# A change to a kernel

A Trainium2 kernel in raw Bass. Each change is traced through the code before it is run; then its result is given, and at the end why.

## The kernel

This version passes the check below.

~~~python
from contextlib import ExitStack
import concourse.bass as bass
from concourse import mybir
F32 = mybir.dt.float32
F32R = mybir.dt.float32r
F16 = mybir.dt.float16
I32 = mybir.dt.int32
U32 = mybir.dt.uint32
ALU = mybir.AluOpType
ACT = mybir.ActivationFunctionType
P = 128
ONEHOT = 10
RING = 4
MAX_ROUND = 4
LOW_BITS = 12
BLOCKS = 4
def plan(table_rows):
    nt = len(table_rows)
    least = min(table_rows)
    small = [f for f in range(nt) if table_rows[f] == least]
    first = ONEHOT - 7
    onehot = sorted(small[-7:] + small[:first])
    runs = []
    for n in range(nt + 1):
        if n - 1 in onehot:
            continue
        if runs and runs[-1][-1] == n - 1 and len(runs[-1]) < MAX_ROUND:
            runs[-1].append(n)
        else:
            runs.append([n])
    return onehot, runs[1:] + runs[:1]
def pair_weight_pieces(nv, half, per_chunk):
    def triu(n, m):
        return n * nv - n * (n + 1) // 2 + m - n - 1
    pieces = []
    for m in range(nv - 1):
        pieces.append((triu(m, m + 1), min(half, nv - 1 - m), m // per_chunk, m % per_chunk * half, 1))
    for n in range(half):
        pieces.append((triu(n, nv - half + n), 1, (nv - 1) // per_chunk, (nv - 1) % per_chunk * half + n, 1))
        m = nv - half + n
        while m < nv - 1:
            cnt = min(nv - 1 - m, per_chunk - m % per_chunk)
            pieces.append((triu(n, m + 1), cnt, m // per_chunk, m % per_chunk * half + n + nv - m - 1, half - 1))
            m += cnt
    return pieces
def dlrm_tower(nc, r_dense, ids, tables, W1, b1, W2, b2, W3, out):
    B, NT = ids.shape
    D = r_dense.shape[1]
    F1, F2 = W1.shape[1], W2.shape[1]
    NV = NT + 1
    HALF = (NV - 1) // 2
    PAIRS = NV * HALF
    TILES = B // P
    UNITS = TILES // 2
    END = UNITS - 1
    Q = 2 * P
    NJ, NI = 4, P // 4
    PER = NI // BLOCKS
    F1C, F2C = F1 // P, F2 // P
    PC = -(-PAIRS // P)
    MC = NV // PC
    KP = MC * HALF
    K = ONEHOT
    LOOKS_FIRST = ((1, 0), (3, 2), (5, 4), (6, 7), (8,), (9,))
    LOOKS = ((0, 2), (4, 6), (7, 8), (9, 1), (3,), (5,))
    WHOLE = (1, 3, 5)
    IDS_PLACE = 7
    onehot, rounds = plan([t.shape[0] for t in tables])
    NR = len(rounds)
    flat = [n for r in rounds for n in r]
    place = {n: i for i, n in enumerate(flat)}
    dense_round = [r for r in range(NR) if 0 in rounds[r]][0]
    V = tables[onehot[0]].shape[0]
    CH = 8
    VP = V // CH
    VP16 = VP // 16 * 16
    assert VP * CH == V and VP <= P and V <= 2048 and D == P and F1C == 4 and F2C == 2 and K % 2 == 0
    assert NV % 2 == 1 and MC * PC == NV and KP <= P and 2 * PER * NV <= 512 and dense_round == NR - 1
    w1_pieces = pair_weight_pieces(NV, HALF, MC)
    STORED = 16 * NJ
    SHUFFLED = 16 * (PC + 1)
    WEIGHTS = 16 * (len(w1_pieces) + 5)
    dots = nc.dram_tensor("dots", (2, NV, NV, Q), F32, kind="Internal").ap()
    dots_last = nc.dram_tensor("dots_last", (2, NV, NV, P), F32, kind="Internal").ap()
    ids_rows = nc.dram_tensor("ids_rows", (UNITS, K, Q), F16, kind="Internal").ap()
    with ExitStack() as ctx:
        def sb(name, shape, dt):
            return ctx.enter_context(nc.sbuf_tensor(name, shape, dt))
        def psum(name, shape, dt):
            return ctx.enter_context(nc.psum_tensor(name, shape, dt))
        def sem(name):
            return ctx.enter_context(nc.semaphore(name))
        T = sb("T", [P, 3, P, NV], F32)
        tab_hi = sb("tab_hi", [P, K, CH, D], F32R)
        tab_lo = sb("tab_lo", [P, K, CH, D], F32R)
        hot = sb("hot", [P, 2, CH, Q], F32R)
        rows = sb("rows", [P, 2, len(flat), D], F32)
        gram = sb("gram", [P, 2, NV, Q // NJ], F32)
        pairs = sb("pairs", [P, 2, PC, Q], F32)
        dense = sb("dense", [P, 2, Q], F32)
        w1 = sb("w1", [P, PC + 1, F1], F32)
        w2 = sb("w2", [P, F1C, F2], F32)
        w3 = sb("w3", [P, F2], F32)
        bias1 = sb("bias1", [P, F1C], F32)
        bias2 = sb("bias2", [P, F2], F32)
        h1 = sb("h1", [P, F1C, Q], F32)
        y = sb("y", [P, TILES], F32)
        ids_all = sb("ids_all", [P, TILES, NT], I32)
        ids_first = sb("ids_first", [P, NT], I32)
        ids_near = sb("ids_near", [P, 2, K, Q], F16)
        ident = sb("ident", [P, P], F32)
        minus_row = sb("minus_row", [P, 1], F32)
        spare = T[:, 2].rearrange("p q n -> p (q n)")
        ids_hot = spare[:, 2 * CH * D:2 * CH * D + K * (TILES - 1) + P]
        ident_half = spare[0:K, 5 * CH * D // 2:5 * CH * D // 2 + P * K // 2].bitcast(F16).rearrange("p (k o) -> p k o", k=K)
        ids_t = rows[:, 1, IDS_PLACE:].rearrange("p n d -> p (n d)").bitcast(F16)[0:K, 0:B]
        def table_at(region, first):
            return region[:, first:first + CH * D].rearrange("p (c d) -> p c d", c=CH)
        gram_flat = gram[:].rearrange("p s n q -> p (s n q)")
        raw_slots = [table_at(spare, 0), table_at(spare, CH * D), table_at(gram_flat, 2 * CH * D)]
        whole_raw = [table_at(w1[:].rearrange("p c f -> p (c f)"), 0), table_at(pairs[:].rearrange("p a c q -> p (a c q)"), 0),
                     table_at(h1[:].rearrange("p f q -> p (f q)"), 0)]
        in_turn = [k for k in range(K) if k not in WHOLE]
        raw = [whole_raw[WHOLE.index(k)] if k in WHOLE else raw_slots[in_turn.index(k) % 3] for k in range(K)]
        top = [table_at(gram_flat, 0), table_at(gram_flat, CH * D),
               table_at(w2[:].rearrange("p c f -> p (c f)"), 0)]
        look_ps = psum("look_ps", [P, RING, 512], F32)
        gram_ps = psum("gram_ps", [P, 2, 512], F32)
        mlp_ps = psum("mlp_ps", [P, 2, 2, Q], F32)
        ids_first_landed = sem("ids_first_landed")
        ids_landed = sem("ids_landed")
        dense_landed = [sem(f"dense_landed{l}") for l in range(2)]
        rows_landed = [[sem(f"rows_landed{l}_{r}") for r in range(NR)] for l in range(2)]
        ids_rows_stored = sem("ids_rows_stored")
        ids_near_landed = [sem(f"ids_near_landed{i}") for i in range(2)]
        raw_landed = [sem(f"raw_landed{k}") for k in range(K)]
        weights_landed = sem("weights_landed")
        dots_stored = sem("dots_stored")
        shuffled = [sem(f"shuffled{i}") for i in range(2)]
        dots_last_stored = [sem(f"dots_last_stored{l}") for l in range(2)]
        shuffled_last = [[sem(f"shuffled_last{l}_{c}") for c in range(PC)] for l in range(2)]
        stored = sem("stored")
        ident_zero = sem("ident_zero")
        ident_ready = sem("ident_ready")
        ident_half_ready = sem("ident_half_ready")
        minus_row_ready = sem("minus_row_ready")
        ids_hot_ready = sem("ids_hot_ready")
        ids_turned = sem("ids_turned")
        ids_t_ready = sem("ids_t_ready")
        ids_spread = sem("ids_spread")
        ids_relative = sem("ids_relative")
        top_ready = sem("top_ready")
        hi_ready = sem("hi_ready")
        lo_ready = sem("lo_ready")
        hot_ready = sem("hot_ready")
        hot_looked = sem("hot_looked")
        turned = sem("turned")
        look_free = sem("look_free")
        dense_ready = sem("dense_ready")
        gram_done = sem("gram_done")
        gram_free = sem("gram_free")
        l1_done = sem("l1_done")
        h1_ready = sem("h1_ready")
        l2_done = sem("l2_done")
        biased = sem("biased")
        y_ready = sem("y_ready")
        ids_v = ids.rearrange("(p t) f -> p t f", p=P)
        dense_v = r_dense.rearrange("(p t) d -> p t d", p=P)
        def second(u):
            return 1 + u % 2
        def T_tile(u, l):
            return T[:, l * second(u)]
        def T_unit(u):
            return T[:, 0:second(u) + 1:second(u)]
        def looks(u):
            return LOOKS if u else LOOKS_FIRST
        looked_first = [k for g in LOOKS_FIRST for k in g]
        looked = [k for g in LOOKS for k in g]
        def look_count(u, k):
            return K * u + (looked if u else looked_first).index(k) + 1
        def split_count(k):
            return looked.index(k) + 1
        def first_half(u):
            return [("turn", u, 1, 0), ("turn", u, 1, 1), ("look", u + 1, 0), ("turn", u, 1, 2), ("look", u + 1, 1),
                    ("turn", u, 1, 3), ("turn", u, 1, 4), ("look", u + 1, 2)]
        def second_half(u):
            return [("turn", u + 1, 0, 0), ("turn", u + 1, 0, 1), ("look", u + 1, 3), ("turn", u + 1, 0, 2),
                    ("turn", u + 1, 0, 3), ("look", u + 1, 4), ("turn", u + 1, 0, 4), ("look", u + 1, 5)]
        START = [("look", 0, 0), ("look", 0, 1), ("turn", 0, 0, 0), ("look", 0, 2), ("turn", 0, 0, 1),
                 ("look", 0, 3), ("turn", 0, 0, 2), ("look", 0, 4), ("turn", 0, 0, 3), ("turn", 0, 0, 4),
                 ("look", 0, 5)]
        order = list(START)
        for u in range(END):
            order += first_half(u) + second_half(u)
        order += [("turn", END, 1, r) for r in range(NR)]
        use_of = {key: i for i, key in enumerate(order)}
        assert NR == 5 and K == 10 and len(use_of) == len(order) == UNITS * (len(LOOKS) + 2 * NR)
        def bank_of(key):
            return use_of[key] % RING
        def spread_bank(j):
            return [mlp_ps[:, 1].rearrange("p f q -> p (f q)"), gram_ps[:, 0], gram_ps[:, 1],
                    mlp_ps[:, 0].rearrange("p f q -> p (f q)"), look_ps[:, 3]][j]
        def ids_bank(g):
            return [mlp_ps[:, 1].rearrange("p f q -> p (f q)"), gram_ps[:, 0], gram_ps[:, 1],
                    mlp_ps[:, 0].rearrange("p f q -> p (f q)")][g]
        def l1_order(u):
            return (2, 3, 0, 1) if u == END - 1 else (0, 1, 2, 3)
        def last_l1(l, f):
            if l == 0:
                return look_ps[:, f // 2, f % 2 * P:(f % 2 + 1) * P]
            return [mlp_ps[:, 0, 0], mlp_ps[:, 1, 0], gram_ps[:, 0], gram_ps[:, 1]][f][:, 0:P]
        def last_l2(l):
            return look_ps[:, 2 + l, 0:F2]
        def dots_store(rows_dram, j, first, end):
            at = 64 * (j // 2) + NV * (j % 2)
            return (rows_dram.rearrange("m n (j i) -> m n j i", j=NJ)[:, :, j],
                    gram[at:at + NV, j % 2, :, first:end])
        def pairs_load(rows_dram, c, dst):
            samples, step = rows_dram.shape[2], NV + 1
            count = min(MC, NV - 1 - MC * c)
            src = rows_dram.rearrange("m n s -> (m n s)")[(MC * c * step + 1) * samples:
                                                          ((MC * c + count) * step + 1) * samples]
            src = src.rearrange("(m x) -> m x", m=count)[:, 0:HALF * samples]
            return dst[0:count * HALF], src.rearrange("m (k s) -> m k s", k=HALF)
        def far_load(rows_dram, dst):
            first, step = (NV - HALF) * NV, NV + 1
            return (dst[KP - HALF:KP],
                    rows_dram.rearrange("m n s -> (m n) s")[first:first + (HALF - 1) * step + 1:step])
        def last_pairs(l, c):
            return pairs[0:KP, END % 2, c, l * P:(l + 1) * P]
        block = ctx.enter_context(nc.Block())
        @block.sync
        def _(sp):
            def load_raw(k):
                if k not in WHOLE and in_turn.index(k) >= 3:
                    sp.wait_ge(lo_ready, in_turn.index(k) - 2)
                src = tables[onehot[k]].rearrange("(p c) d -> p c d", c=CH)
                sp.dma_start(raw[k][0:VP16], src[0:VP16]).then_inc(raw_landed[k], 16)
                sp.dma_start(raw[k][VP16:VP], src[VP16:VP]).then_inc(raw_landed[k], 16)
            def load_dense(u, l):
                t = 2 * u + l
                if u > 0:
                    sp.wait_ge(turned, NR * (t - 1))
                sp.dma_start(rows[:, l, place[0], :], dense_v[:, t, :]).then_inc(dense_landed[l], 16)
            def load_ids_near(u):
                if u >= 2:
                    sp.wait_ge(hot_ready, K * (u - 1))
                sp.dma_start(ids_near[:, u % 2], ids_rows[u:u + 1].rearrange("u k q -> u (k q)")
                             .to_broadcast([P, K * Q])).then_inc(ids_near_landed[u % 2], 16)
            def load_pair_weights(c):
                for w_row, cnt, chunk, r, step in w1_pieces:
                    if chunk == c:
                        sp.dma_start(w1[r:r + step * (cnt - 1) + 1:step, c, :], W1[w_row:w_row + cnt, :]
                                     ).then_inc(weights_landed, 16)
            def load_small_weights():
                sp.dma_start(w1[:, PC, :], W1[PAIRS:PAIRS + D, :]).then_inc(weights_landed, 16)
                with nc.allow_non_contiguous_dma(reason="a few hundred words"):
                    sp.dma_start(bias1[:], b1.rearrange("(c p) -> p c", p=P)).then_inc(weights_landed, 16)
                sp.dma_start(w3[:], W3.rearrange("f o -> o f").to_broadcast([P, F2])).then_inc(weights_landed, 16)
                sp.dma_start(bias2[:], b2.rearrange("(o f) -> o f", o=1).to_broadcast([P, F2])).then_inc(weights_landed, 16)
            def shuffle(u):
                if u >= 2:
                    sp.wait_ge(shuffled[u % 2], SHUFFLED * (u // 2))
                sp.wait_ge(gram_free, 2 * BLOCKS * (u + 1))
                for j in range(NJ):
                    sp.dma_start(*dots_store(dots[u % 2], j, 0, 2 * NI)).then_inc(dots_stored, 16)
                if u >= 2:
                    sp.wait_ge(l1_done, 2 * (u - 1))
                sp.wait_ge(dots_stored, STORED * (u + 1))
                for c in range(PC):
                    sp.dma_start(*pairs_load(dots[u % 2], c, pairs[0:KP, u % 2, c])).then_inc(shuffled[u % 2], 16)
                sp.dma_start(*far_load(dots[u % 2], pairs[0:KP, u % 2, PC - 1])).then_inc(shuffled[u % 2], 16)
            def shuffle_last(l, groups, chunks):
                sp.wait_ge(gram_free, BLOCKS * (2 * END + l + 1))
                for j in groups:
                    sp.dma_start(*dots_store(dots_last[l], j, l * NI, (l + 1) * NI)).then_inc(dots_last_stored[l], 16)
                if l == 0:
                    sp.wait_ge(l1_done, 2 * (END - 1))
                sp.wait_ge(dots_last_stored[l], STORED)
                for c in chunks:
                    sp.dma_start(*pairs_load(dots_last[l], c, last_pairs(l, c))).then_inc(shuffled_last[l][c], 16)
                if l == 0:
                    sp.dma_start(*far_load(dots_last[l], last_pairs(l, PC - 1))).then_inc(shuffled_last[l][PC - 1], 16)
            sp.dma_start(ids_first[:], ids_v[:, 0, :]).then_inc(ids_first_landed, 16)
            sp.dma_start(ids_all[:], ids_v).then_inc(ids_landed, 16)
            for k in range(6):
                load_raw(k)
            load_dense(0, 0)
            load_raw(6)
            load_small_weights()
            load_raw(7)
            sp.wait_ge(ids_t_ready, UNITS)
            sp.dma_start(ids_rows.rearrange("u k q -> k u q"), ids_t.rearrange("k (u q) -> k u q", u=UNITS)
                         ).then_inc(ids_rows_stored, 16)
            load_raw(8)
            sp.wait_ge(ids_rows_stored, 16)
            load_ids_near(1)
            load_raw(9)
            load_dense(0, 1)
            load_pair_weights(2)
            for u in range(END):
                load_dense(u + 1, 0)
                if u + 2 < UNITS:
                    load_ids_near(u + 2)
                load_dense(u + 1, 1)
                if u == 0:
                    sp.wait_ge(lo_ready, split_count(WHOLE[0]))
                    load_pair_weights(0)
                    sp.wait_ge(lo_ready, split_count(WHOLE[1]))
                shuffle(u)
                if u == 0:
                    load_pair_weights(1)
                    sp.wait_ge(hi_ready, K)
                    sp.wait_ge(lo_ready, K)
                    sp.dma_start(w2[:], W2.rearrange("(c p) f -> p c f", p=P)).then_inc(weights_landed, 16)
            shuffle_last(0, range(NJ), range(PC))
            shuffle_last(1, range(NJ // 2), range(0, PC, 2))
            sp.wait_ge(y_ready, 2 * UNITS)
            sp.dma_start(out.rearrange("(p t) o -> p (t o)", p=P), y[:]).then_inc(stored, 16)
            sp.wait_ge(stored, 16)
        @block.gpsimd
        def _(pool):
            nc.gpsimd.memset(ident[:], 0.0).then_inc(ident_zero, 1)
            pool.wait_ge(ident_zero, 1)
            nc.gpsimd.affine_select(out=ident[:], in_=ident[:], compare_op=ALU.not_equal, fill=1.0, base=0,
                                    pattern=[[-1, P]], channel_multiplier=1).then_inc(ident_ready, 1)
            nc.gpsimd.iota(minus_row[:], pattern=[[0, 1]], base=0, channel_multiplier=-CH,
                           allow_small_or_imprecise_dtypes=True).then_inc(minus_row_ready, 1)
            def gather(t):
                if t == 0:
                    pool.wait_ge(ids_first_landed, 16)
                if t == 1:
                    pool.wait_ge(ids_landed, 16)
                index = ids_first if t == 0 else ids_all[:, t]
                for r in range(NR):
                    if t >= 2:
                        pool.wait_ge(turned, NR * (t - 2) + r + 1)
                    if t == 1 and r == 2:
                        pool.wait_ge(ids_rows_stored, 16)
                    for n in rounds[r]:
                        if n == 0:
                            continue
                        pool.indirect_dma_start(
                            rows[:, t % 2, place[n], :], None, tables[n - 1],
                            bass.IndirectOffsetOnAxis(ap=index[:, n - 1:n].bitcast(U32), axis=0),
                        ).then_inc(rows_landed[t % 2][r], 16)
            for t in range(TILES):
                gather(t)
        @block.vector
        def _(dve):
            def split(k):
                i = split_count(k) - 1
                lead = top[2 if k in WHOLE else i % 2]
                dve.wait_ge(raw_landed[k], 32)
                if k in WHOLE:
                    dve.wait_ge(hot_looked, look_count(0, k))
                    dve.wait_ge(hi_ready, i)
                    dve.wait_ge(lo_ready, i)
                elif i >= 2:
                    dve.wait_ge(hi_ready, i - 1)
                nc.vector.tensor_scalar(lead[:VP].bitcast(I32), raw[k][:VP].bitcast(I32), -(1 << LOW_BITS),
                                        None, ALU.bitwise_and).then_inc(top_ready, 1)
                dve.wait_ge(top_ready, i + 1)
                nc.vector.tensor_tensor(tab_lo[:VP, k], raw[k][:VP], lead[:VP], ALU.subtract).then_inc(lo_ready, 1)
            def compare(u, at):
                k = (looked if u else looked_first)[at]
                if u == 0:
                    dve.wait_ge(ids_relative, k // 2 * 2 + 2)
                else:
                    dve.wait_ge(ids_relative, K * (u + 1))
                if K * u + at >= 2:
                    dve.wait_ge(hot_looked, K * u + at - 1)
                for c in range(CH):
                    eq = nc.vector.tensor_scalar(hot[:VP, at % 2, c], ids_near[:VP, u % 2, k], float(c), None,
                                                 ALU.is_equal)
                eq.then_inc(hot_ready, 1)
            def dense_out(u, l):
                if u >= 2:
                    dve.wait_ge(l1_done, 2 * (u - 1))
                dve.wait_ge(look_free, use_of["turn", u, l, dense_round] + 1)
                if u == END:
                    dst = dense[:, u % 2, l * P:(l + 1) * P].rearrange("p (g s i) -> p g s i", g=2, s=2)
                else:
                    dst = dense[:, u % 2].rearrange("p (g s l i) -> p l g s i", g=2, s=2, l=2)[:, l]
                nc.vector.tensor_copy(dst, T_tile(u, l)[:, :, 0].rearrange("p (g i s) -> p g s i", g=2, s=2)
                                      ).then_inc(dense_ready, 1)
            def gram_out(u, l):
                if u == 0 and l == 0:
                    dve.wait_ge(hi_ready, len(in_turn))
                if u > 0 and l == 0:
                    dve.wait_ge(dots_stored, STORED * u)
                for b in range(BLOCKS):
                    dve.wait_ge(gram_done, BLOCKS * (2 * u + l) + b + 1)
                    first = l * NI + b * PER
                    nc.vector.tensor_copy(gram[:, :, :, first:first + PER],
                                          gram_ps[:, b % 2, 0:2 * PER * NV].rearrange("p (i s n) -> p s n i", s=2, n=NV)
                                          ).then_inc(gram_free, 1)
            def y_out(u):
                if u == 0:
                    dve.wait_ge(weights_landed, WEIGHTS)
                dve.wait_ge(l2_done, u + 1)
                sums = mlp_ps[:, 0]
                nc.vector.tensor_tensor(sums, sums, bias2[:].rearrange("p (l f) -> p l f", l=1).to_broadcast([P, 2, F2]),
                                        ALU.add).then_inc(biased, 1)
                dve.wait_ge(biased, u + 1)
                for l in range(2):
                    nc.vector.scalar_tensor_tensor(sums[:, l], sums[:, l], 0.0, w3[:], ALU.max, ALU.mult,
                                                   accum_out=y[:, 2 * u + l:2 * u + l + 1]).then_inc(y_ready, 1)
            def last_y_out(l):
                dve.wait_ge(l2_done, UNITS + l)
                nc.vector.tensor_tensor(last_l2(l), last_l2(l), bias2[:], ALU.add).then_inc(biased, 1)
                dve.wait_ge(biased, UNITS + l)
                nc.vector.scalar_tensor_tensor(last_l2(l), last_l2(l), 0.0, w3[:], ALU.max, ALU.mult,
                                               accum_out=y[:, 2 * END + l:2 * END + l + 1]).then_inc(y_ready, 1)
            nc.vector.memset(ids_hot[:, K * TILES:], 0.0).then_inc(ids_hot_ready, 1)
            dve.wait_ge(ident_ready, 1)
            nc.vector.tensor_copy(ident_half, ident[0:K, 0:K].rearrange("p (k o) -> p k o", o=1).to_broadcast([K, K, P])
                                  ).then_inc(ident_half_ready, 1)
            dve.wait_ge(ids_landed, 16)
            ids_hot_v = ids_hot[:, 0:K * TILES].rearrange("p (t k) -> p t k", k=K)
            nc.vector.tensor_copy(ids_hot_v[:, :, 0:1], ids_all[:, :, onehot[0]:onehot[0] + 1]).then_inc(ids_hot_ready, 1)
            nc.vector.tensor_copy(ids_hot_v[:, :, 1:3], ids_all[:, :, onehot[1]:onehot[2] + 1]).then_inc(ids_hot_ready, 1)
            nc.vector.tensor_copy(ids_hot_v[:, :, 3:], ids_all[:, :, onehot[3]:onehot[-1] + 1]).then_inc(ids_hot_ready, 1)
            compare(0, 0)
            split(looked_first[1])
            compare(0, 1)
            split(looked_first[3])
            compare(0, 2)
            compare(0, 3)
            split(looked_first[5])
            compare(0, 4)
            split(looked_first[6])
            compare(0, 5)
            for at in range(6, K):
                if at > 6:
                    split(looked_first[at])
                compare(0, at)
            compare(1, 0)
            dense_out(0, 0)
            compare(1, 1)
            for u in range(END):
                gram_out(u, 0)
                for at in range(2, 6):
                    compare(u + 1, at)
                if u > 1:
                    y_out(u - 2)
                dense_out(u, 1)
                if u == 0:
                    split(WHOLE[0])
                compare(u + 1, 6)
                if u > 0:
                    compare(u + 1, 7)
                gram_out(u, 1)
                if u == 0:
                    compare(u + 1, 7)
                    split(WHOLE[1])
                compare(u + 1, 8)
                if u == 0:
                    split(WHOLE[2])
                compare(u + 1, 9)
                if u + 2 < UNITS:
                    compare(u + 2, 0)
                dense_out(u + 1, 0)
                if u + 2 < UNITS:
                    compare(u + 2, 1)
            gram_out(END, 0)
            y_out(END - 2)
            dense_out(END, 1)
            gram_out(END, 1)
            y_out(END - 1)
            last_y_out(0)
            last_y_out(1)
        @block.scalar
        def _(act):
            def hi_out(k):
                i = split_count(k) - 1
                act.wait_ge(top_ready, i + 1)
                nc.scalar.copy(tab_hi[:VP, k], top[2 if k in WHOLE else i % 2][:VP]).then_inc(hi_ready, 1)
            def spread_out(j):
                act.wait_ge(ids_spread, j + 1)
                nc.scalar.activation(ids_near[:VP, 0, 2 * j:2 * j + 2], spread_bank(j)[:VP].rearrange(
                    "p (k q) -> p k q", k=2), ACT.Identity, bias=minus_row[:VP]).then_inc(ids_relative, 2)
            def make_relative(u):
                act.wait_ge(ids_near_landed[u % 2], 16 * ((u + 1) // 2))
                nc.scalar.activation(ids_near[:VP, u % 2], ids_near[:VP, u % 2], ACT.Identity,
                                     bias=minus_row[:VP]).then_inc(ids_relative, K)
            def look_out(u, g):
                if g == 0 and u > 0:
                    act.wait_ge(gram_done, BLOCKS * (2 * u - 1))
                ks = sorted(looks(u)[g])
                act.wait_ge(hot_looked, max(look_count(u, k) for k in ks))
                n0 = onehot[ks[0]] + 1
                src = look_ps[:, bank_of(("look", u, g))]
                if len(ks) == 1:
                    nc.scalar.copy(T_unit(u)[:, :, :, n0], src[:, 0:Q].rearrange("p (l q) -> p l q", l=2)
                                   ).then_inc(look_free, 1)
                else:
                    n1 = onehot[ks[1]] + 1
                    nc.scalar.copy(T_unit(u)[:, :, :, n0:n1 + 1:n1 - n0].rearrange("p l q n -> p n l q"),
                                   src.rearrange("p (n l q) -> p n l q", n=2, l=2)).then_inc(look_free, 1)
            def turn_out(u, l, r):
                n, cnt = rounds[r][0], len(rounds[r])
                act.wait_ge(turned, NR * (2 * u + l) + r + 1)
                if r == dense_round and u > 0:
                    act.wait_ge(dense_ready, 2 * u - 1 + l)
                nc.scalar.copy(T_tile(u, l)[:, :, n:n + cnt].rearrange("p q n -> p n q"),
                               look_ps[:, bank_of(("turn", u, l, r)), 0:cnt * P].rearrange("p (n q) -> p n q", n=cnt)
                               ).then_inc(look_free, 1)
            def h1_out(u, half):
                if u == 0 and half == 0:
                    act.wait_ge(weights_landed, WEIGHTS)
                act.wait_ge(l1_done, 2 * u + half + 1)
                if u > 0 and half == 0:
                    act.wait_ge(l2_done, u)
                for f in l1_order(u)[half * F1C // 2:(half + 1) * F1C // 2]:
                    by_sample = h1[:, f].rearrange("p (l g i s) -> p g s l i", l=2, g=2, s=2)
                    by_pair = mlp_ps[:, f // 2, f % 2].rearrange("p (g s l i) -> p g s l i", g=2, s=2, l=2)
                    for g in range(2):
                        relu = nc.scalar.activation(by_sample[:, g], by_pair[:, g], ACT.Relu, bias=bias1[:, f:f + 1])
                    relu.then_inc(h1_ready, 1)
            def last_h1_out(l):
                for step in range(F1C if l else F1C // 2):
                    act.wait_ge(l1_done, 2 * END + 2 * l + step + 1)
                    for f in ([step] if l else [2 * step, 2 * step + 1]):
                        nc.scalar.activation(h1[:, f, l * P:(l + 1) * P].rearrange("p (g i s) -> p g s i", g=2, s=2),
                                             last_l1(l, f).rearrange("p (g s i) -> p g s i", g=2, s=2),
                                             ACT.Relu, bias=bias1[:, f:f + 1]).then_inc(h1_ready, 1)
            def last_store(groups):
                act.wait_ge(gram_free, BLOCKS * TILES)
                for j in groups:
                    act.dma_start(*dots_store(dots_last[1], j, NI, 2 * NI)).then_inc(dots_last_stored[1], 16)
            def last_load(chunks):
                act.wait_ge(dots_last_stored[1], STORED)
                for c in chunks:
                    act.dma_start(*pairs_load(dots_last[1], c, last_pairs(1, c))).then_inc(shuffled_last[1][c], 16)
                act.dma_start(*far_load(dots_last[1], last_pairs(1, PC - 1))).then_inc(shuffled_last[1][PC - 1], 16)
            act.wait_ge(ids_turned, 1)
            nc.scalar.copy(ids_t[:, 0:Q], mlp_ps[0:K, 0, 0]).then_inc(ids_t_ready, 1)
            act.wait_ge(minus_row_ready, 1)
            for j in range(K // 2):
                spread_out(j)
            hi_out(0)
            look_out(0, 0)
            hi_out(2)
            for g in range(4):
                cnt = min(2, UNITS - 1 - 2 * g)
                act.wait_ge(ids_turned, g + 2)
                nc.scalar.copy(ids_t[:, (2 * g + 1) * Q:(2 * g + 1 + cnt) * Q], ids_bank(g)[0:K, 0:cnt * Q]
                               ).then_inc(ids_t_ready, cnt)
            look_out(0, 1)
            turn_out(0, 0, 0)
            hi_out(4)
            hi_out(6)
            look_out(0, 2)
            turn_out(0, 0, 1)
            hi_out(7)
            make_relative(1)
            hi_out(8)
            look_out(0, 3)
            turn_out(0, 0, 2)
            hi_out(9)
            look_out(0, 4)
            turn_out(0, 0, 3)
            turn_out(0, 0, 4)
            look_out(0, 5)
            for u in range(END):
                turn_out(u, 1, 0)
                turn_out(u, 1, 1)
                look_out(u + 1, 0)
                turn_out(u, 1, 2)
                look_out(u + 1, 1)
                turn_out(u, 1, 3)
                turn_out(u, 1, 4)
                if u == 0:
                    hi_out(WHOLE[0])
                look_out(u + 1, 2)
                turn_out(u + 1, 0, 0)
                if u > 0:
                    h1_out(u - 1, 0)
                    h1_out(u - 1, 1)
                if u + 2 < UNITS:
                    make_relative(u + 2)
                turn_out(u + 1, 0, 1)
                look_out(u + 1, 3)
                if u == 0:
                    hi_out(WHOLE[1])
                turn_out(u + 1, 0, 2)
                turn_out(u + 1, 0, 3)
                if u == 0:
                    hi_out(WHOLE[2])
                look_out(u + 1, 4)
                turn_out(u + 1, 0, 4)
                look_out(u + 1, 5)
            turn_out(END, 1, 0)
            turn_out(END, 1, 1)
            h1_out(END - 1, 0)
            turn_out(END, 1, 2)
            turn_out(END, 1, 3)
            h1_out(END - 1, 1)
            turn_out(END, 1, 4)
            last_store(range(NJ // 2, NJ))
            last_h1_out(0)
            last_load(range(1, PC, 2))
            last_h1_out(1)
        @block.tensor
        def _(pe):
            def take_bank(key):
                if use_of[key] >= RING:
                    pe.wait_ge(look_free, use_of[key] - RING + 1)
                return bank_of(key)
            def look(u, g):
                bank = take_bank(("look", u, g))
                for k in looks(u)[g]:
                    at, slot = sorted(looks(u)[g]).index(k), (look_count(u, k) - 1) % 2
                    dst = look_ps[:, bank, at * Q:(at + 1) * Q]
                    pe.wait_ge(hot_ready, look_count(u, k))
                    if u == 0 and k in WHOLE:
                        pe.wait_ge(raw_landed[k], 32)
                        for c in range(CH):
                            mm = pe.matmul(dst, raw[k][:VP, c], hot[:VP, slot, c].bitcast(F32),
                                           start=(c == 0), stop=(c == CH - 1))
                        mm.then_inc(hot_looked, 1)
                        continue
                    if u <= 1:
                        pe.wait_ge(hi_ready, split_count(k))
                        pe.wait_ge(lo_ready, split_count(k))
                    for c in range(CH):
                        for half, w in enumerate((tab_hi, tab_lo)):
                            mm = pe.matmul(dst, w[:VP, k, c], hot[:VP, slot, c],
                                           start=(c == 0 and half == 0), stop=(c == CH - 1 and half == 1))
                    mm.then_inc(hot_looked, 1)
            def turn(u, l, r):
                if r == dense_round:
                    pe.wait_ge(dense_landed[l], 16 * (u + 1))
                pe.wait_ge(rows_landed[l][r], 16 * (len(rounds[r]) - (r == dense_round)) * (u + 1))
                bank = take_bank(("turn", u, l, r))
                for i, n in enumerate(rounds[r]):
                    mm = pe.transpose(look_ps[:, bank, i * P:(i + 1) * P], rows[:, l, place[n], :], ident[:])
                mm.then_inc(turned, 1)
            def products(u, l, b):
                t = 2 * u + l
                if b == 0:
                    pe.wait_ge(look_free, use_of["turn", u, l, NR - 1] + 1)
                    if l == 0:
                        pe.wait_ge(look_free, use_of["look", u, len(looks(u)) - 1] + 1)
                if BLOCKS * t + b >= 2:
                    pe.wait_ge(gram_free, BLOCKS * t + b - 1)
                src = T_tile(u, l).rearrange("p (g i s) n -> p g i (s n)", g=2, s=2)
                for i in range(b * PER, (b + 1) * PER):
                    for g in range(2):
                        at = (i - b * PER) * 2 * NV
                        mm = pe.matmul(gram_ps[64 * g:64 * g + 2 * NV, b % 2, at:at + 2 * NV], src[:, g, i],
                                       src[:, g, i], start=True, stop=True)
                mm.then_inc(gram_done, 1)
            def layer1(u, first, end):
                for i in range(first, end):
                    f, c = l1_order(u)[i // (PC + 1)], i % (PC + 1)
                    if i == 0:
                        if u == 0:
                            pe.wait_ge(weights_landed, WEIGHTS)
                        pe.wait_ge(shuffled[u % 2], SHUFFLED * (u // 2 + 1))
                        pe.wait_ge(dense_ready, 2 * u + 2)
                    if u > 0 and c == 0 and f == 0:
                        pe.wait_ge(y_ready, 2 * u)
                    if u > 0 and c == 0 and f == 2:
                        pe.wait_ge(h1_ready, F1C * u)
                    kk = P if c == PC else KP
                    rhs = dense[:, u % 2] if c == PC else pairs[:kk, u % 2, c]
                    mm = pe.matmul(mlp_ps[:, f * 2 // F1C, f % 2], w1[:kk, c, f * P:(f + 1) * P], rhs,
                                   start=(c == 0), stop=(c == PC))
                    if c == PC and f % 2 == 1:
                        mm.then_inc(l1_done, 1)
            def layer2(u):
                pe.wait_ge(h1_ready, F1C * (u + 1))
                for l in range(2):
                    for c in range(F1C):
                        mm = pe.matmul(mlp_ps[:, 0, l], h1[:, c, l * P:(l + 1) * P], w2[:, c],
                                       start=(c == 0), stop=(c == F1C - 1))
                mm.then_inc(l2_done, 1)
            def last_layer1(l):
                def product(f, c, first):
                    if c == PC:
                        rhs, kk = dense[:, END % 2, l * P:(l + 1) * P], P
                    else:
                        pe.wait_ge(shuffled_last[l][c], 32 if c == PC - 1 else 16)
                        rhs, kk = pairs[:KP, END % 2, c, l * P:(l + 1) * P], KP
                    return pe.matmul(last_l1(l, f), w1[:kk, c, f * P:(f + 1) * P], rhs,
                                     start=(c == first), stop=(c == PC - 1))
                pe.wait_ge(dense_ready, 2 * END + l + 1)
                if l == 0:
                    for f in range(F1C):
                        for c in (PC, *range(PC)):
                            mm = product(f, c, PC)
                        if f % 2 == 1:
                            mm.then_inc(l1_done, 1)
                    return
                for f in range(F1C):
                    product(f, PC, PC)
                for c in range(PC):
                    for f in range(F1C):
                        mm = product(f, c, PC)
                        if c == PC - 1:
                            mm.then_inc(l1_done, 1)
            def last_layer2(l):
                for c in range(F1C):
                    pe.wait_ge(h1_ready, F1C * (END + l) + c + 1)
                    mm = pe.matmul(last_l2(l), h1[:, c, l * P:(l + 1) * P], w2[:, c],
                                   start=(c == 0), stop=(c == F1C - 1))
                mm.then_inc(l2_done, 1)
            def turn_ids(t, dst):
                return pe.transpose(dst, ids_hot[:, t * K:t * K + P], ident[:])
            pe.wait_ge(ident_ready, 1)
            pe.wait_ge(ids_hot_ready, 4)
            for t in range(2):
                mm = turn_ids(t, mlp_ps[:, 0, 0, t * P:(t + 1) * P])
            mm.then_inc(ids_turned, 1)
            pe.wait_ge(ident_half_ready, 1)
            pe.wait_ge(ids_t_ready, 1)
            for k in range(K):
                mm = pe.matmul(spread_bank(k // 2)[:, k % 2 * Q:(k % 2 + 1) * Q], ident_half[:, k], ids_t[:, 0:Q],
                               start=True, stop=True)
                if k % 2 == 1:
                    mm.then_inc(ids_spread, 1)
            look(0, 0)
            pe.wait_ge(ids_relative, K)
            for t in range(2, TILES):
                g, at = (t // 2 - 1) // 2, (t - 2) % 4
                mm = turn_ids(t, ids_bank(g)[:, at * P:(at + 1) * P])
                if at == 3 or t == TILES - 1:
                    mm.then_inc(ids_turned, 1)
            look(0, 1)
            turn(0, 0, 0)
            look(0, 2)
            turn(0, 0, 1)
            look(0, 3)
            turn(0, 0, 2)
            look(0, 4)
            turn(0, 0, 3)
            turn(0, 0, 4)
            look(0, 5)
            pe.wait_ge(ids_t_ready, UNITS)
            for u in range(END):
                turn(u, 1, 0)
                if u > 1:
                    layer2(u - 2)
                for b in range(BLOCKS):
                    products(u, 0, b)
                turn(u, 1, 1)
                look(u + 1, 0)
                turn(u, 1, 2)
                look(u + 1, 1)
                turn(u, 1, 3)
                turn(u, 1, 4)
                look(u + 1, 2)
                if u > 0:
                    layer1(u - 1, 0, 8)
                turn(u + 1, 0, 0)
                if u > 0:
                    layer1(u - 1, 8, 16)
                for b in range(BLOCKS):
                    products(u, 1, b)
                turn(u + 1, 0, 1)
                look(u + 1, 3)
                turn(u + 1, 0, 2)
                turn(u + 1, 0, 3)
                look(u + 1, 4)
                turn(u + 1, 0, 4)
                look(u + 1, 5)
            turn(END, 1, 0)
            layer2(END - 2)
            for b in range(BLOCKS):
                products(END, 0, b)
            turn(END, 1, 1)
            layer1(END - 1, 0, 8)
            turn(END, 1, 2)
            layer1(END - 1, 8, 12)
            turn(END, 1, 3)
            layer1(END - 1, 12, 16)
            turn(END, 1, 4)
            layer2(END - 1)
            for b in range(BLOCKS):
                products(END, 1, b)
            last_layer1(0)
            last_layer2(0)
            pe.wait_ge(y_ready, 2 * (UNITS - 1))
            pe.wait_ge(gram_free, BLOCKS * TILES)
            last_layer1(1)
            last_layer2(1)
_INS = ['r_dense', 'ids'] + [f'tbl_{i}' for i in range(26)] + ['W_top1', 'b_top1', 'W_top2', 'b_top2', 'W_top3']
def kernel(**inputs):
    import numpy as _np
    import concourse.bacc as _bacc
    from concourse import mybir as _mybir
    from concourse.bass_utils import run_bass_kernel_spmd as _run
    nc = _bacc.Bacc("TRN2", target_bir_lowering=False, num_devices=1)
    arrays, args = {}, []
    for name in _INS:
        a = _np.ascontiguousarray(inputs[name])
        arrays[f"in_{name}_dram"] = a
        args.append(nc.dram_tensor(f"in_{name}_dram", a.shape, _mybir.dt.from_np(a.dtype), kind="ExternalInput").ap())
    out = nc.dram_tensor("out_0_dram", (inputs['r_dense'].shape[0], 1), _mybir.dt.float32, kind="ExternalOutput").ap()
    dlrm_tower(nc, args[0], args[1], args[2:28], *args[28:33], out)
    r = _run(nc, [arrays], core_ids=[0])
    return r.results[0]["out_0_dram"]
~~~

## The check

Each version is built for the chip and then run in the instruction-level simulator with its race detector on. The run must end, and the outputs must be finite and agree with the reference within bounds. A version can fail by a data race, a semaphore race, a deadlock, NaN or inf, wrong values, a read of memory that it has not written, or a refusal by the build. The simulator fills memory that was never written with NaN and refuses most reads of bytes that still belong to an earlier tile.

## Change 1, to the kernel above

~~~diff
--- before.py
+++ after.py
@@ -244,7 +244,7 @@
                 sp.dma_start(rows[:, l, place[0], :], dense_v[:, t, :]).then_inc(dense_landed[l], 16)
             def load_ids_near(u):
                 if u >= 2:
-                    sp.wait_ge(hot_ready, K * (u - 1))
+                    sp.wait_ge(hot_ready, 2 * K * (u - 1))
                 sp.dma_start(ids_near[:, u % 2], ids_rows[u:u + 1].rearrange("u k q -> u (k q)")
                              .to_broadcast([P, K * Q])).then_inc(ids_near_landed[u % 2], 16)
             def load_pair_weights(c):
@@ -353,7 +353,7 @@
                 lead = top[2 if k in WHOLE else i % 2]
                 dve.wait_ge(raw_landed[k], 32)
                 if k in WHOLE:
-                    dve.wait_ge(hot_looked, look_count(0, k))
+                    dve.wait_ge(hot_looked, 2 * look_count(0, k))
                     dve.wait_ge(hi_ready, i)
                     dve.wait_ge(lo_ready, i)
                 elif i >= 2:
@@ -368,12 +368,13 @@
                     dve.wait_ge(ids_relative, k // 2 * 2 + 2)
                 else:
                     dve.wait_ge(ids_relative, K * (u + 1))
-                if K * u + at >= 2:
-                    dve.wait_ge(hot_looked, K * u + at - 1)
-                for c in range(CH):
-                    eq = nc.vector.tensor_scalar(hot[:VP, at % 2, c], ids_near[:VP, u % 2, k], float(c), None,
-                                                 ALU.is_equal)
-                eq.then_inc(hot_ready, 1)
+                for half in range(2):
+                    if K * u + at >= 2:
+                        dve.wait_ge(hot_looked, 2 * (K * u + at - 2) + half + 1)
+                    for c in range(half * CH // 2, (half + 1) * CH // 2):
+                        eq = nc.vector.tensor_scalar(hot[:VP, at % 2, c], ids_near[:VP, u % 2, k], float(c), None,
+                                                     ALU.is_equal)
+                    eq.then_inc(hot_ready, 1)
             def dense_out(u, l):
                 if u >= 2:
                     dve.wait_ge(l1_done, 2 * (u - 1))
@@ -488,7 +489,7 @@
                 if g == 0 and u > 0:
                     act.wait_ge(gram_done, BLOCKS * (2 * u - 1))
                 ks = sorted(looks(u)[g])
-                act.wait_ge(hot_looked, max(look_count(u, k) for k in ks))
+                act.wait_ge(hot_looked, 2 * max(look_count(u, k) for k in ks))
                 n0 = onehot[ks[0]] + 1
                 src = look_ps[:, bank_of(("look", u, g))]
                 if len(ks) == 1:
@@ -613,22 +614,24 @@
                 for k in looks(u)[g]:
                     at, slot = sorted(looks(u)[g]).index(k), (look_count(u, k) - 1) % 2
                     dst = look_ps[:, bank, at * Q:(at + 1) * Q]
-                    pe.wait_ge(hot_ready, look_count(u, k))
-                    if u == 0 and k in WHOLE:
+                    whole = u == 0 and k in WHOLE
+                    if whole:
                         pe.wait_ge(raw_landed[k], 32)
-                        for c in range(CH):
-                            mm = pe.matmul(dst, raw[k][:VP, c], hot[:VP, slot, c].bitcast(F32),
-                                           start=(c == 0), stop=(c == CH - 1))
-                        mm.then_inc(hot_looked, 1)
-                        continue
-                    if u <= 1:
+                    elif u <= 1:
                         pe.wait_ge(hi_ready, split_count(k))
                         pe.wait_ge(lo_ready, split_count(k))
                     for c in range(CH):
-                        for half, w in enumerate((tab_hi, tab_lo)):
-                            mm = pe.matmul(dst, w[:VP, k, c], hot[:VP, slot, c],
-                                           start=(c == 0 and half == 0), stop=(c == CH - 1 and half == 1))
-                    mm.then_inc(hot_looked, 1)
+                        if c % (CH // 2) == 0:
+                            pe.wait_ge(hot_ready, 2 * look_count(u, k) - 1 + c // (CH // 2))
+                        if whole:
+                            mm = pe.matmul(dst, raw[k][:VP, c], hot[:VP, slot, c].bitcast(F32),
+                                           start=(c == 0), stop=(c == CH - 1))
+                        else:
+                            for part, w in enumerate((tab_hi, tab_lo)):
+                                mm = pe.matmul(dst, w[:VP, k, c], hot[:VP, slot, c],
+                                               start=(c == 0 and part == 0), stop=(c == CH - 1 and part == 1))
+                        if c % (CH // 2) == CH // 2 - 1:
+                            mm.then_inc(hot_looked, 1)
             def turn(u, l, r):
                 if r == dense_round:
                     pe.wait_ge(dense_landed[l], 16 * (u + 1))
~~~

### Trace

1. The hunks in order.
   - `load_ids_near`: the `hot_ready` threshold becomes `2 * K * (u - 1)`. It touches `ids_near[:, u % 2]`.
   - `split`: for WHOLE tables the `hot_looked` threshold becomes `2 * look_count(0, k)`. It touches `top[2]` and the WHOLE `raw` regions.
   - `compare`: one run of 8 `is_equal` writes becomes two runs of 4, each with its own `hot_looked` wait and `hot_ready` increment. It touches `hot[:VP, at % 2, c]`.
   - `look_out`: the `hot_looked` threshold doubles. It touches `look_ps` and `T`.
   - `look`: the WHOLE and split paths share one loop. `hot_ready` is waited on at c = 0 and c = 4, `hot_looked` is incremented at c = 3 and c = 7, and the table waits now come before the `hot_ready` wait.

2. Users of the two semaphores. `hot_ready` is raised only in `compare` and waited on in `load_ids_near` and `look`. `hot_looked` is raised only in `look` and waited on in `split`, `compare` and `look_out`. All of these are in the diff, so no waiter keeps the old unit. Each semaphore has one raising engine, whose increments come in program order.

3. `load_ids_near`. Load u overwrites `ids_near[:, u % 2]`, last read by `compare(u-2, 0..9)`. The compares of units 0..u-2 number K(u-1) and each now adds 2, giving 2K(u-1). For u = 2 that is 20, reached at the second half of `compare(0, 9)`. For u = 7 it is 120, the second half of `compare(5, 9)`. `make_relative(u)` then follows `ids_near_landed`. The reuse is covered exactly.

4. Indices in `compare`. `half * CH // 2` gives 0 and 4, and the ends are 4 and 8, so c runs 0..3 and then 4..7. `eq` is the last write of each half. With n = K*u + at, half h raises `hot_ready` to 2n + h + 1. K is even, so `at % 2` equals n % 2.

5. Can half h of compare n overwrite data that look n-2 still needs?
   - Look m raises `hot_looked` to 2m+1 after c = 3 and to 2m+2 after c = 7. The wait is `2 * (K * u + at - 2) + half + 1`, that is 2(n-2) + h + 1.
   - n = 2: half 0 waits for 1, the first half of look 0; half 1 waits for 2, its second half.
   - n = 35: the waits are 67 and 68, the two halves of look 33, in the same slot 1.
   - n = 79: the waits are 155 and 156, the halves of look 77.
   - The increment sits on the matmul at c = 3, and for a split table on its `tab_lo` part, the last reader of that chunk. The Trainium skill's TensorE page states that matmuls start and complete in program order, so earlier chunk readers are finished too. The half being written is exactly the half released.

6. Does look n see its own chunks? The wait is `2 * look_count(u, k) - 1 + c // (CH // 2)`, and `look_count` is n + 1.
   - c = 0 waits for 2n+1; c = 4 waits for 2n+2.
   - First look, n = 0: 1 and 2. Middle, n = 33: 67 and 68. Last, n = 79: 159 and 160.
   - These match the values in step 4, and `slot` = n % 2. Nothing reads chunks 4..7 before the second wait. A weight load pulled ahead takes its stationary operand from `raw` or the tables, not from `hot`; those are waited on before the loop.

7. Are table waits lost in the merged paths? For `whole`, `raw_landed[k]` at 32 stands before the loop. Otherwise, for u <= 1, both `hi_ready` and `lo_ready` are waited on. For u = 1 a WHOLE table takes the `elif` branch, as the old code did. For u > 1 the tables were already acquired in unit 1. Every matmul keeps its operands, and `start` and `stop` fall on the same products. The renamed `part` also leaves no clash with another name. Dtypes agree: WHOLE uses raw F32 with the bitcast `hot`, and the split path uses F32R on both sides.

8. Is an increment in the middle of an accumulation group harmful? The c = 3 matmul has `stop` false and raises a semaphore. Nobody reads PSUM on that odd value: `look_out` waits for 2 × the largest count. For look (0, 0), ks = {0, 1}, the largest count is 2 and the wait is 4, the c = 7 increment of the second table. For (0, 4), table 8 alone has count 9 and waits for 18. The copy starts only after both groups end, so engines do not meet in one bank.

9. `split` of WHOLE tables. Table 1 is first in `LOOKS_FIRST`, count 1, and waits for 2. Table 3 has count 3 and waits for 6; table 5 has count 5 and waits for 10. Each value is the c = 7 increment of that table's look, so the fp32 reads of `raw[k]` have ended. `load_pair_weights` and later writers of those regions still wait on `lo_ready`, raised after it, directly or, for `h1_out`, through `weights_landed`.

10. Could PE reach a PSUM bank earlier than before? With half of `hot` ready it may begin up to four chunks sooner. `take_bank` precedes the loop and holds reuse until `look_free`. Bank 3 also held `spread_bank(4)`; its first look is (0, 2), use 3, with no `look_free` wait, but `pe.wait_ge(ids_relative, K)` after `look(0, 0)` stands before it. `look(0, 0)` uses bank 0, which no spread uses. That ordering never rested on `hot_ready`.

11. Is there a cycle? Half 0 of compare n needs half 0 of look n-2, half 1 needs half 1 of look n-2, and look n needs compare n. All point backwards.
    - Start: `compare(0,0)` and `compare(0,1)` have no `hot_looked` wait. `compare(0,2)` half 0 needs 1, from look 0 (table 1), which needs only `raw_landed[1]` and `hot_ready` 1.
    - PE now waits for `hi_ready` before `hot_ready`, but DVE's splits and compares retain their order, and both waits were needed before by the same look. `split(looked_first[1])` stands before `compare(0, 1)`, and no split of a non-WHOLE table waits on PE.
    - ACT's `hi_out` order is unchanged. In unit 0, `split(WHOLE[0])` waits for look 0, long past.
    - End: unit 7's compares finish at 160 and PE's last wait is 160.

12. Operands. Slices `hot[:VP, at % 2, c]` keep their form, and no buffer grows. The new increments sit on the engine instructions themselves, which the Trainium skill's PSUM page calls the way to signal completion.

13. Weighing. The riskiest new access is the half-0 rewrite of a `hot` slot while PE still reads chunks 4..7 of look n-2. `2 * (K * u + at - 2) + half + 1`, met by the c = 3 increment, closes it since the halves are disjoint chunks. All thresholds are doubled consistently and no fault was found; the forecast is that the version passes.

Verdict before the run: it passes the check (chance of passing: 95 in 100).

### Result

The version passed the check. It also gave the right result on a Trainium2 chip.

## Why change 1 passed

A near version failed with a data race:

~~~text
RaceCondition: Single-core race (core 0)
WRITE(ids_near) without proper synchronization with prior op READ(ids_near) which is DVE instruction #99, but this WRITE is only synchronized with DVE instructions through #89. The current op is SDMA packets on HWDGE queue of SP (qSPDynamicHW) engines 0,1,2,3,4,5,6,7,8,9,10,11,12,13,14,15 (#64 on engine 0).
[cut]
~~~

From that version to this one:

~~~diff
--- before.py
+++ after.py
@@ -245,5 +245,5 @@
             def load_ids_near(u):
                 if u >= 2:
-                    sp.wait_ge(hot_ready, K * (u - 1))
+                    sp.wait_ge(hot_ready, 2 * K * (u - 1))
                 sp.dma_start(ids_near[:, u % 2], ids_rows[u:u + 1].rearrange("u k q -> u (k q)")
                              .to_broadcast([P, K * Q])).then_inc(ids_near_landed[u % 2], 16)
~~~

The easiest place to break is a waiter left counting whole compares, since each compare now raises `hot_ready` twice. Load u overwrites `ids_near[:, u % 2]`, last read by `compare(u-2, 9)`. `sp.wait_ge(hot_ready, 2 * K * (u - 1))` asks for 20 at u = 2, exactly that compare's second half.

The near version differs only here. Its `K * (u - 1)` asks for 10, the second half of `compare(0, 4)`. Other waits happen to carry the load further: `load_dense(1, 0)`, earlier on SP, waits for `turned` 5, which PE reaches after `look(0, 4)`, whose table 8 needs `compare(0, 8)`.

Counting DVE compute instructions from 1 puts the last write of `compare(0, 8)` at #89 and that of `compare(0, 9)` at #99, the two numbers in the message. So the pair is very likely `load_ids_near(2)` against `compare(0, 9)`.

The rule comes from the code: where nothing else orders the overwrite after the last reader, its threshold must be met only when the increment that covers that reader has arrived. Elsewhere, each half of a `hot` slot is rewritten only after `2 * (K * u + at - 2) + half + 1`, raised by the matmul that last reads that half.

The trace in hindsight. The forecast was right. Step 3 decided the line that the near version lacks; steps 5 and 6 closed the half-slot handoff, and their counts recompute.

Step 11 is false in "no split of a non-WHOLE table waits on PE". It holds for direct waits only: `split(6)` waits for `hi_ready` 2, raised by `hi_out(2)`, which ACT issues after `look_out(0, 0)`, which waits for `hot_looked` 4 from PE. That dependence points back to `look(0, 0)`, so no cycle follows, and the run ended.

The values for unit 7 (120, n = 79, 160) rest on eight units, a size not printed; the `range(4)` id loop fits eight or nine. The result settles the doubts over deadlock and the mid-group increment, in simulator and on chip.

To carry over. When a producer's one semaphore increment is split into two, recount every waiter on that semaphore, including DMA loads that reuse an input buffer of the producer, and check that each threshold names the increment that covers the last access to the bytes it guards: one half's increment where only that half is touched, the final one where the whole buffer is.
